# Layer-0 linear attention: the key sum over token tiles moves from TensorE accumulation to GpSimd adds, and the residual keep step shifts by one trip

A Trainium2 kernel in raw Bass, reviewed for correctness before it was run.

## The reference

~~~python
import numpy as np
import jax
import jax.numpy as jnp
def _softmax(x, axis=-1):
    return jax.nn.softmax(x, axis=axis)
def _gelu(x):
    return jax.nn.gelu(x, approximate=True)
def _silu(x):
    return jax.nn.silu(x)
def _sigmoid(x):
    return jax.nn.sigmoid(x)
def _layernorm(x, axis=-1, eps=1e-05):
    m = jnp.mean(x, axis=axis, keepdims=True)
    v = jnp.var(x, axis=axis, keepdims=True)
    return (x - m) / jnp.sqrt(v + eps)
def _scatter_add(tgt, idx, src, axis=0):
    return tgt.at[idx].add(src)
def _segment_sum(src, seg, n):
    return jax.ops.segment_sum(src, seg, n)
kernel_name = 'mk_seq_postln_d2_jaxref_r8_9c2f17'
def setup_inputs(seed: int=0):
    np.random.seed(seed)
    _w = jnp.asarray
    def _L0_attn_setup():
        import jax, jax.numpy as jnp
        import numpy as np
        H = 16
        KVH = 4
        D = 128
        HID = 256
        EPS = 1e-06
        GROUPS = H // KVH
        def elu_plus_one(x):
            return jax.nn.elu(x) + 1.0
        def _repeat_kv(x, b, s):
            x = x.reshape(b, s, KVH, 1, D)
            x = jnp.broadcast_to(x, (b, s, KVH, GROUPS, D))
            return x.reshape(b, s, H * D)
        def _split_heads(x, b, s, nh):
            return x.reshape(b, s, nh, D).transpose(0, 2, 1, 3)
        key = jax.random.key(seed)
        ks = jax.random.split(key, 8)
        s = 0.02
        return {'hidden_states': jax.random.normal(ks[0], (2, 512, HID), jnp.float32), 'Wq': jax.random.normal(ks[1], (H * D, HID), jnp.float32) * s, 'bq': jnp.zeros((H * D,), jnp.float32), 'Wk': jax.random.normal(ks[2], (KVH * D, HID), jnp.float32) * s, 'bk': jnp.zeros((KVH * D,), jnp.float32), 'Wv': jax.random.normal(ks[3], (KVH * D, HID), jnp.float32) * s, 'bv': jnp.zeros((KVH * D,), jnp.float32), 'Wo': jax.random.normal(ks[4], (HID, H * D), jnp.float32) * s}
    _L0_attn_in = _L0_attn_setup()
    def _L0_ffn_setup():
        import jax, jax.numpy as jnp
        import numpy as np
        B, T, D = (4, 128, 256)
        N, S, H = (8, 8, 8)
        ETA = 1.0
        key = jax.random.key(seed)
        ks = jax.random.split(key, 9)
        return {'x': jax.random.normal(ks[0], (B, T, D), jnp.float32), 'select_weight': jax.random.normal(ks[1], (N, D, S), jnp.float32) / D, 'select_mean_diff': jax.random.normal(ks[2], (N, D), jnp.float32) / D, 'imp_center': jax.random.normal(ks[3], (N,), jnp.float32), 'imp_slope': jax.random.normal(ks[4], (N,), jnp.float32) * 5.0, 'lora_update': jax.random.normal(ks[5], (N, D, H), jnp.float32) * 0.02, 'lora_degen': jax.random.normal(ks[6], (N, D, H), jnp.float32) * 0.02, 'bias_w': jax.random.normal(ks[7], (N, D), jnp.float32) * 0.02, 'debias_w': jax.random.normal(ks[8], (N, D), jnp.float32) * 0.02}
    _L0_ffn_in = _L0_ffn_setup()
    def _L1_attn_setup():
        import jax, jax.numpy as jnp
        import numpy as np
        D_MODEL = 256
        NUM_HEADS = 16
        HEAD_DIM = D_MODEL // NUM_HEADS
        key = jax.random.key(seed)
        ks = jax.random.split(key, 6)
        B, T = (4, 256)
        x = jax.random.normal(ks[0], (B, T, D_MODEL), dtype=jnp.float32)
        s = 1.0 / np.sqrt(D_MODEL)
        Wq = jax.random.normal(ks[1], (D_MODEL, D_MODEL), dtype=jnp.float32) * s
        Wk = jax.random.normal(ks[2], (D_MODEL, D_MODEL), dtype=jnp.float32) * s
        Wv = jax.random.normal(ks[3], (D_MODEL, D_MODEL), dtype=jnp.float32) * s
        Wo = jax.random.normal(ks[4], (D_MODEL, D_MODEL), dtype=jnp.float32) * s
        bo = jax.random.normal(ks[5], (D_MODEL,), dtype=jnp.float32) * 0.01
        return {'x': x, 'Wq': Wq, 'Wk': Wk, 'Wv': Wv, 'Wo': Wo, 'bo': bo}
    _L1_attn_in = _L1_attn_setup()
    def _L1_ffn_setup():
        import jax, jax.numpy as jnp
        import numpy as np
        B, S, H = (4, 256, 256)
        E = 8
        F = H // E
        TOPK = 2
        LORA_R = 16
        LORA_SCALE = 1.0
        key = jax.random.key(seed)
        ks = jax.random.split(key, 7)
        x = jax.random.normal(ks[0], (B, S, H), dtype=jnp.float32)
        G = jax.random.normal(ks[1], (H, E), dtype=jnp.float32)
        gate_w = jax.random.normal(ks[2], (E, F, H), dtype=jnp.float32) * np.float32(np.sqrt(2.0 / H))
        up_w = jax.random.normal(ks[3], (E, F, H), dtype=jnp.float32) * np.float32(np.sqrt(2.0 / H))
        down_w = jax.random.normal(ks[4], (E, H, F), dtype=jnp.float32) * np.float32(np.sqrt(2.0 / F))
        lora_A = jax.random.normal(ks[5], (E, LORA_R, H), dtype=jnp.float32) * np.float32(np.sqrt(2.0 / H))
        lora_B = jax.random.normal(ks[6], (E, H, LORA_R), dtype=jnp.float32) * np.float32(np.sqrt(2.0 / LORA_R))
        return {'x': x, 'G': G, 'gate_w': gate_w, 'up_w': up_w, 'down_w': down_w, 'lora_A': lora_A, 'lora_B': lora_B}
    _L1_ffn_in = _L1_ffn_setup()
    _d = {'L0_attn_hidden_states': _L0_attn_in['hidden_states'], 'L0_attn_Wq': _L0_attn_in['Wq'], 'L0_attn_bq': _L0_attn_in['bq'], 'L0_attn_Wk': _L0_attn_in['Wk'], 'L0_attn_bk': _L0_attn_in['bk'], 'L0_attn_Wv': _L0_attn_in['Wv'], 'L0_attn_bv': _L0_attn_in['bv'], 'L0_attn_Wo': _L0_attn_in['Wo'], 'L0_ffn_select_weight': _L0_ffn_in['select_weight'], 'L0_ffn_select_mean_diff': _L0_ffn_in['select_mean_diff'], 'L0_ffn_imp_center': _L0_ffn_in['imp_center'], 'L0_ffn_imp_slope': _L0_ffn_in['imp_slope'], 'L0_ffn_lora_update': _L0_ffn_in['lora_update'], 'L0_ffn_lora_degen': _L0_ffn_in['lora_degen'], 'L0_ffn_bias_w': _L0_ffn_in['bias_w'], 'L0_ffn_debias_w': _L0_ffn_in['debias_w'], 'L1_attn_Wq': _L1_attn_in['Wq'], 'L1_attn_Wk': _L1_attn_in['Wk'], 'L1_attn_Wv': _L1_attn_in['Wv'], 'L1_attn_Wo': _L1_attn_in['Wo'], 'L1_attn_bo': _L1_attn_in['bo'], 'L1_ffn_G': _L1_ffn_in['G'], 'L1_ffn_gate_w': _L1_ffn_in['gate_w'], 'L1_ffn_up_w': _L1_ffn_in['up_w'], 'L1_ffn_down_w': _L1_ffn_in['down_w'], 'L1_ffn_lora_A': _L1_ffn_in['lora_A'], 'L1_ffn_lora_B': _L1_ffn_in['lora_B']}
    _x0 = _d['L0_attn_hidden_states']
    _d['L0_attn_hidden_states'] = jax.random.normal(jax.random.fold_in(jax.random.key(seed), 1), (4, 512, 256), dtype=_x0.dtype)
    del _x0
    return _d
def reference(L0_attn_hidden_states, L0_attn_Wq, L0_attn_bq, L0_attn_Wk, L0_attn_bk, L0_attn_Wv, L0_attn_bv, L0_attn_Wo, L0_ffn_select_weight, L0_ffn_select_mean_diff, L0_ffn_imp_center, L0_ffn_imp_slope, L0_ffn_lora_update, L0_ffn_lora_degen, L0_ffn_bias_w, L0_ffn_debias_w, L1_attn_Wq, L1_attn_Wk, L1_attn_Wv, L1_attn_Wo, L1_attn_bo, L1_ffn_G, L1_ffn_gate_w, L1_ffn_up_w, L1_ffn_down_w, L1_ffn_lora_A, L1_ffn_lora_B):
    def _L0_attn_ref(hidden_states, Wq, bq, Wk, bk, Wv, bv, Wo):
        import jax, jax.numpy as jnp
        import numpy as np
        H = 16
        KVH = 4
        D = 128
        HID = 256
        EPS = 1e-06
        GROUPS = H // KVH
        def elu_plus_one(x):
            return jax.nn.elu(x) + 1.0
        def _repeat_kv(x, b, s):
            x = x.reshape(b, s, KVH, 1, D)
            x = jnp.broadcast_to(x, (b, s, KVH, GROUPS, D))
            return x.reshape(b, s, H * D)
        def _split_heads(x, b, s, nh):
            return x.reshape(b, s, nh, D).transpose(0, 2, 1, 3)
        b, s, _ = hidden_states.shape
        q = hidden_states @ Wq.T + bq
        k = hidden_states @ Wk.T + bk
        v = hidden_states @ Wv.T + bv
        k = _repeat_kv(k, b, s)
        v = _repeat_kv(v, b, s)
        q = _split_heads(q, b, s, H)
        k = _split_heads(k, b, s, H)
        v = _split_heads(v, b, s, H)
        sq = elu_plus_one(q)
        sk = elu_plus_one(k)
        kv = jnp.einsum('bhsd,bhse->bhde', sk, v)
        qkv = jnp.einsum('bhsd,bhde->bhse', sq, kv)
        k_sum = sk.sum(axis=2)
        norm = jnp.einsum('bhsd,bhd->bhs', sq, k_sum)
        attn = qkv / (norm[..., None] + EPS)
        attn = attn.transpose(0, 2, 1, 3).reshape(b, s, H * D)
        return attn @ Wo.T
    def _L0_ffn_ref(x, select_weight, select_mean_diff, imp_center, imp_slope, lora_update, lora_degen, bias_w, debias_w):
        import jax, jax.numpy as jnp
        import numpy as np
        B, T, D = (4, 128, 256)
        N, S, H = (8, 8, 8)
        ETA = 1.0
        x_diff = x[:, None, :, :] - select_mean_diff[None, :, None, :]
        x_diff = x_diff / jnp.linalg.norm(x_diff, axis=3, keepdims=True)
        cont = jnp.einsum('nds,bntd->bnts', select_weight, x_diff) ** 2
        score = cont.sum(axis=-1)
        gate = jax.nn.sigmoid(imp_slope[None, :, None] * (score - imp_center[None, :, None]))
        sel_scale = gate.max(axis=1)[..., None]
        sel_idx = gate.argmax(axis=1)
        debias = jnp.take(debias_w, sel_idx, axis=0)
        bias = jnp.take(bias_w, sel_idx, axis=0)
        upd = jnp.take(lora_update, sel_idx, axis=0)
        dgn = jnp.take(lora_degen, sel_idx, axis=0)
        x_debias = x - debias
        mod_x = jnp.einsum('btdh,btd->bth', upd, x_debias)
        degen_up = jnp.einsum('btdh,bth->btd', dgn, mod_x)
        mod_x_bias = ETA * (bias + degen_up)
        return (1.0 - sel_scale) * x + sel_scale * mod_x_bias
    def _L1_attn_ref(x, Wq, Wk, Wv, Wo, bo):
        import jax, jax.numpy as jnp
        import numpy as np
        D_MODEL = 256
        NUM_HEADS = 16
        HEAD_DIM = D_MODEL // NUM_HEADS
        B, T, D = x.shape
        H, hd = (NUM_HEADS, HEAD_DIM)
        q = (x @ Wq).reshape(B, T, H, hd).transpose(0, 2, 1, 3)
        k = (x @ Wk).reshape(B, T, H, hd).transpose(0, 2, 1, 3)
        v = (x @ Wv).reshape(B, T, H, hd).transpose(0, 2, 1, 3)
        logits = jnp.einsum('bhqd,bhkd->bhqk', q, k) / jnp.sqrt(jnp.float32(hd))
        weights = jax.nn.softmax(logits, axis=-1)
        ctx = jnp.einsum('bhqk,bhkd->bhqd', weights, v)
        ctx = jnp.transpose(ctx, (0, 1, 3, 2)).reshape(B, T, D)
        return ctx @ Wo + bo
    def _L1_ffn_ref(x, G, gate_w, up_w, down_w, lora_A, lora_B):
        import jax, jax.numpy as jnp
        import numpy as np
        B, S, H = (4, 256, 256)
        E = 8
        F = H // E
        TOPK = 2
        LORA_R = 16
        LORA_SCALE = 1.0
        scores = jax.nn.softmax(jnp.einsum('bsh,he->bse', x, G), axis=-1)
        value, indices = jax.lax.top_k(scores, TOPK)
        onehot = jax.nn.one_hot(indices, E, dtype=value.dtype)
        w = jnp.einsum('bsk,bske->bse', value, onehot)
        gate = jax.nn.silu(jnp.einsum('bsh,efh->bsef', x, gate_w))
        up = jnp.einsum('bsh,efh->bsef', x, up_w)
        gated = gate * up
        out = jnp.einsum('bsef,bse,ehf->bsh', gated, w, down_w)
        lr = jnp.einsum('bsh,erh->bser', x, lora_A)
        out = out + LORA_SCALE * jnp.einsum('bser,bse,ehr->bsh', lr, w, lora_B)
        return out
    x = L0_attn_hidden_states
    x = _layernorm(x + _L0_attn_ref(x, L0_attn_Wq, L0_attn_bq, L0_attn_Wk, L0_attn_bk, L0_attn_Wv, L0_attn_bv, L0_attn_Wo), axis=-1)
    x = _layernorm(x + _L0_ffn_ref(x, L0_ffn_select_weight, L0_ffn_select_mean_diff, L0_ffn_imp_center, L0_ffn_imp_slope, L0_ffn_lora_update, L0_ffn_lora_degen, L0_ffn_bias_w, L0_ffn_debias_w), axis=-1)
    x = _layernorm(x + _L1_attn_ref(x, L1_attn_Wq, L1_attn_Wk, L1_attn_Wv, L1_attn_Wo, L1_attn_bo), axis=-1)
    x = _layernorm(x + _L1_ffn_ref(x, L1_ffn_G, L1_ffn_gate_w, L1_ffn_up_w, L1_ffn_down_w, L1_ffn_lora_A, L1_ffn_lora_B), axis=-1)
    return x
_drawn_inputs = setup_inputs
def setup_inputs(seed=0):
    import zlib
    import numpy as np
    out = dict(_drawn_inputs(seed))
    spreads = {'L0_attn_bq': (0.0, 2.0), 'L0_attn_bk': (0.0, 2.0), 'L0_attn_bv': (0.0, 0.1)}
    factors = {'L0_attn_Wq': 49.291,
     'L0_attn_Wk': 34.366,
     'L0_ffn_select_weight': 64.0,
     'L0_ffn_select_mean_diff': 64.0,
     'L0_ffn_debias_w': 27.904}
    for name, (base, spread) in spreads.items():
        noise = np.random.default_rng([zlib.crc32(name.encode()), seed]).standard_normal(out[name].shape)
        drawn = base * np.exp(spread * noise) if base else spread * noise
        out[name] = jnp.asarray(drawn.astype(out[name].dtype))
    for name, factor in factors.items():
        out[name] = (out[name] * factor).astype(out[name].dtype)
    return out
~~~

## The kernel before

This version passed the check below.

Parts that the change does not touch are left out, as marked.

~~~python
from contextlib import ExitStack
import concourse.bass as bass
from concourse import mybir
F32 = mybir.dt.float32
F32R = mybir.dt.float32r
ALU = mybir.AluOpType
ACT = mybir.ActivationFunctionType
AX = mybir.AxisListType
P = 128
B, T, D = 4, 512, 256
KD = D // P
NT = T // P
LN_EPS = 1e-5
H0, G0, DH0 = 16, 4, 128
J0 = H0 // G0
DEN_EPS = 1e-6
ORDER0 = [(g, j) for j in range(J0) for g in range(G0)]
def split_passes(lhs_hi, lhs_lo, rhs_hi, rhs_lo):
    return [(lhs_lo, rhs_hi), (lhs_hi, rhs_lo), (lhs_hi, rhs_hi)]
def rows(x):
    return x.rearrange("b (c p h) d -> p (b c) (h d)", p=P, h=2)
def at_least(eng, sem, value):
    if not isinstance(value, int) or value > 0:
        eng.wait_ge(sem, value)
def tiles(x, b):
    return x[:, NT * b:NT * (b + 1), :] if isinstance(b, int) else x[:, bass.ds(NT * b, NT), :]
class Steps:
    def __init__(self, eng, sem, each, b):
        self.eng, self.sem, self.base, self.n = eng, sem, each * b, 0
    def __call__(self, *instructions):
        for ins in instructions:
            self.n += 1
            ins.then_inc(self.sem, 1)
        self.eng.wait_ge(self.sem, self.base + self.n)
MERGE_STEPS = 4
def merge_stats(dve, step, bn, tmp, mean_neg, var):
    half_n = D // 2
    mean_e, m2_e, mean_o, m2_o = (bn[:, :, i:i + 1] for i in (1, 2, 4, 5))
    dist, m2, dist2 = (tmp[:, :, i:i + 1] for i in range(3))
    step(dve.tensor_tensor(dist, mean_e, mean_o, ALU.subtract),
         dve.scalar_tensor_tensor(out=m2, in0=m2_e, scalar=2 * half_n * LN_EPS, in1=m2_o, op0=ALU.add, op1=ALU.add))
    step(dve.scalar_tensor_tensor(out=mean_neg, in0=dist, scalar=0.5, in1=mean_e, op0=ALU.mult, op1=ALU.subtract),
         dve.scalar_tensor_tensor(out=dist2, in0=dist, scalar=0.25, in1=dist, op0=ALU.mult, op1=ALU.mult))
    return dve.scalar_tensor_tensor(out=var, in0=m2, scalar=1 / (2 * half_n), in1=dist2, op0=ALU.mult, op1=ALU.add)
def layer0_attention(nc, a, xs, stats):
    with ExitStack() as ctx:
        def sb(name, shape, dt=F32):
            return ctx.enter_context(nc.sbuf_tensor(name, [P] + shape, dt))
        def ps(name):
            return ctx.enter_context(nc.psum_tensor(name, [P, 512], F32))
        def sem(name):
            return ctx.enter_context(nc.semaphore(name))
        wkv_hi, wkv_lo = sb("wkv_hi", [KD, 1024], F32R), sb("wkv_lo", [KD, 1024], F32R)
        wq_hi, wq_lo = sb("wq_hi", [KD, H0 * DH0], F32R), sb("wq_lo", [KD, H0 * DH0], F32R)
        wo = sb("wo0", [H0, D])
        bq, bq1, bq_neg = sb("bq", [H0]), sb("bq1", [H0]), sb("bq_neg", [H0])
        bk, bv = sb("bk", [512]), sb("bv", [512])
        ones = sb("ones0", [1])
        part_c, part_m = sb("part_c", [1]), sb("part_m", [1])
        pick_raw, pick = sb("pick_raw", [H0]), sb("pick", [H0], F32R)
        xT = sb("xT", [KD, T])
        xT_hi, xT_lo = sb("xT_hi", [KD, T], F32R), sb("xT_lo", [KD, T], F32R)
        zk, ek = sb("zk", [2, 512]), sb("ek", [2, 512])
        sk, v = sb("sk", [NT, 512]), sb("v0", [NT, 512])
        kvT = sb("kvT", [512])
        ksel = sb("ksel", [G0, J0, 32])
        eq = sb("eq", [3, T])
        sq = sb("sq", [H0, T])
        stage = sq[:, 0:12, :].rearrange("p (s c) n -> p s (c n)", s=3)
        den, rn = sb("den", [T]), sb("rn", [T])
        rn_c, rn_parts = sb("rn_c", [T], F32R), sb("rn_parts", [2, T], F32R)
        m_hi, m_lo = sb("m_hi", [4, 2 * D], F32R), sb("m_lo", [4, 2 * D], F32R)
        s_hi, s_lo = sb("s_hi", [2, T], F32R), sb("s_lo", [2, T], F32R)
        res = sb("res", [NT, D])
        bn, bn_tmp = sb("bn0", [NT, 6]), sb("bn0_tmp", [NT, 3])
        bank_a = [ps("bank_a0"), ps("bank_a1")]
        bank_q = [ps(f"bank_q{i}") for i in range(3)]
        bank_n = ps("bank_n")
        bank_y = ctx.enter_context(nc.psum_tensor("bank_y", [P, 2, 512], F32))
        bank_y4 = bank_y[:, :, :].rearrange("p a (t n) -> p (a t) n", t=2)
        ones_in, kv_bias_in, small_in = sem("ones_in"), sem("kv_bias_in"), sem("small_in")
        wo_in, x_in, xT_in = sem("wo_in"), sem("x_in"), sem("xT_in")
        stage_in = [sem(f"stage_in{s}") for s in range(3)]
        w_hi_ready, w_lo_ready = sem("w_hi_ready"), sem("w_lo_ready")
        setup_done = sem("setup_done")
        xT_hi_ready, xT_lo_ready = sem("xT_hi_ready"), sem("xT_lo_ready")
        k_done, v_done = sem("k_done"), sem("v_done")
        zk_ready, v_ready, ek_ready = sem("zk_ready"), sem("v_ready"), sem("ek_ready")
        ek_capped, sk_ready = sem("ek_capped"), sem("sk_ready")
        kvT_done, ksum_done, kvT_ready, ksel_ready = sem("kvT_done"), sem("ksum_done"), sem("kvT_ready"), sem("ksel_ready")
        q_done, eq_ready, eq_capped, sq_ready = sem("q_done"), sem("eq_ready"), sem("eq_capped"), sem("sq_ready")
        norm_done, den_ready, rn_ready, rn_c_ready, parts_ready = (
            sem("norm_done"), sem("den_ready"), sem("rn_ready"), sem("rn_c_ready"), sem("parts_ready"))
        m_done, m_hi_ready, m_lo_ready = sem("m_done"), sem("m_hi_ready"), sem("m_lo_ready")
        bc_done, scaled, s_hi_ready = sem("bc_done"), sem("scaled"), sem("s_hi_ready")
        s_lo_ready = [sem("s_lo_ready_even"), sem("s_lo_ready_odd")]
        y_done, res_ready, res_kept = sem("y_done"), sem("res_ready"), sem("res_kept")
        bn_ready, merge_step, stats_ready = sem("bn_ready"), sem("merge_step"), sem("stats_ready")
        W_STAGES = [("kv", None), ("q", 0), ("q", 1)]
        N_SMALL = 4
        PARTS_AT = 10
        MAP_AT = (4, 6, 14, 15)
        def w_parts(s):
            kind, k = W_STAGES[s]
            if kind == "kv":
                return wkv_hi[:, :, :].rearrange("p k n -> p (k n)"), wkv_lo[:, :, :].rearrange("p k n -> p (k n)")
            return wq_hi[:, k, :], wq_lo[:, k, :]
        block = ctx.enter_context(nc.Block())
        @block.sync
        def _(sp):
            sp.dma_start(stage[:, 0, :], a["wkvT0"]).then_inc(stage_in[0], 16)
            sp.dma_start(xT[:, :, :], a["xT"][:, 0]).then_inc(xT_in, 16)
            sp.dma_start(ones[:, :], a["ones"]).then_inc(ones_in, 16)
            for dst, name in ((bk, "bk"), (bv, "bv")):
                sp.dma_start(dst[:, :], a[name]).then_inc(kv_bias_in, 16)
            for k in range(KD):
                sp.dma_start(stage[:, 1 + k, :], a["wqT0"][:, k]).then_inc(stage_in[1 + k], 16)
            for dst, name in ((bq, "bq"), (pick_raw, "pick"), (part_c, "part_c"),
                              (part_m, "part_m")):
                sp.dma_start(dst[:, :], a[name]).then_inc(small_in, 16)
            sp.dma_start(wo[:, :, :], a["woT0"]).then_inc(wo_in, 16)
            sp.dma_start(xs[:, :, :].rearrange("p (c h) d -> p c (h d)", h=2), rows(a["x"])).then_inc(x_in, 16)
            with sp.Fori(0, B - 1) as b:
                after = sp.snap(b + 1)
                sp.wait_ge(xT_hi_ready, after)
                sp.wait_ge(xT_lo_ready, after)
                sp.dma_start(xT[:, :, :], a["xT"][:, bass.ds(after, 1)].rearrange("p o k n -> p (o k) n")).then_inc(xT_in, 16)
        @block.gpsimd
        def _(pool):
            pool.memset(ksel[:, :, :, :], 0.0).then_inc(setup_done, 1)
            def scaled_lo(b, n):
                pool.wait_ge(s_hi_ready, H0 * b + n + 1)
                at_least(pool, s_lo_ready[1], H0 // 2 * b + n // 2)
                pool.tensor_tensor(s_lo[:, 1, :], sq[:, n, :], s_hi[:, 1, :].bitcast(F32), ALU.subtract).then_inc(s_lo_ready[1], 1)
            def keep(b):
                pool.wait_ge(res_ready, b + 1)
                pool.wait_ge(s_lo_ready[1], H0 // 2 * (b + 1))
                pool.tensor_copy(tiles(xs, b), res[:, :, :]).then_inc(res_kept, 1)
            def body(b):
                for n in range(1, H0, 2):
                    if n == 1:
                        at_least(pool, res_kept, b)
                    scaled_lo(b, n)
                keep(b)
            body(0)
            with pool.Fori(1, B) as b:
                body(b)
        @block.tensor
        def _(pe):
            def key_value(b, t):
                tok = slice(t * P, (t + 1) * P)
                for part, (bank, done) in enumerate(((bank_a[0], k_done), (bank_a[1], v_done))):
                    if t == 0:
                        at_least(pe, m_lo_ready, 8 * b)
                    else:
                        pe.wait_ge((zk_ready, v_ready)[part], NT * b + t)
                    cols = slice(part * 512, (part + 1) * 512)
                    n = 0
                    for k in range(KD):
                        for lhs, rhs in split_passes(xT_hi[:, k, tok], xT_lo[:, k, tok], wkv_hi[:, k, cols], wkv_lo[:, k, cols]):
                            mm = pe.matmul(bank[:, :], lhs, rhs, start=n == 0, stop=n == 3 * KD - 1)
                            n += 1
                    mm.then_inc(done, 1)
            def state(b):
                pe.wait_ge(ones_in, 16)
                pe.wait_ge(v_ready, NT * b + NT)
                pe.wait_ge(sk_ready, NT * b + NT)
                for g in range(G0):
                    hd = slice(g * DH0, (g + 1) * DH0)
                    for t in range(NT):
                        mm = pe.matmul(bank_a[0][:, hd], v[:, t, hd], sk[:, t, hd], start=t == 0, stop=t == NT - 1)
                mm.then_inc(kvT_done, 1)
                for g in range(G0):
                    hd = slice(g * DH0, (g + 1) * DH0)
                    for t in range(NT):
                        mm = pe.matmul(bank_a[1][:, g:g + 1], sk[:, t, hd], ones[:, :], start=t == 0, stop=t == NT - 1)
                mm.then_inc(ksum_done, 1)
            def query(b, n):
                g, j = ORDER0[n]
                hd = slice((J0 * g + j) * DH0, (J0 * g + j + 1) * DH0)
                if n < 3:
                    at_least(pe, scaled, H0 * b)
                else:
                    pe.wait_ge(sq_ready, H0 * b + n - 2)
                i = 0
                for k in range(KD):
                    for lhs, rhs in split_passes(wq_hi[:, k, hd], wq_lo[:, k, hd], xT_hi[:, k, :], xT_lo[:, k, :]):
                        mm = pe.matmul(bank_q[n % 3][:, :], lhs, rhs, start=i == 0, stop=i == 3 * KD - 1)
                        i += 1
                mm.then_inc(q_done, 1)
            def norm(b, j):
                if j == 0:
                    pe.wait_ge(ksel_ready, b + 1)
                if j % 2 == 0:
                    at_least(pe, den_ready, 2 * b + j // 2)
                pe.wait_ge(sq_ready, H0 * b + G0 * (j + 1))
                for g in range(G0):
                    mm = pe.matmul(bank_n[32 * g:32 * g + 32, :], ksel[:, g, j, :], sq[:, G0 * j + g, :],
                                   start=j % 2 == 0, stop=j % 2 == 1)
                if j % 2 == 1:
                    mm.then_inc(norm_done, 1)
            def output_map(b, p):
                if p == 0:
                    pe.wait_ge(kvT_ready, b + 1)
                elif p == 1:
                    pe.wait_ge(ksel_ready, b + 1)
                else:
                    pe.wait_ge(m_lo_ready, 8 * b + p - 1)
                for i in range(2):
                    g, j = ORDER0[2 * p + i]
                    mm = pe.matmul(bank_a[p % 2][:, i * D:(i + 1) * D], kvT[:, g * DH0:(g + 1) * DH0], wo[:, J0 * g + j, :],
                                   start=True, stop=True)
                mm.then_inc(m_done, 1)
            def factor(b, n):
                g, j = ORDER0[n]
                h = J0 * g + j
                if n % (H0 // 2) == 0:
                    pe.wait_ge(parts_ready, 2 * b + n // (H0 // 2) + 1)
                if n < 3:
                    pe.wait_ge(sq_ready, H0 * b + H0 + n - 2)
                else:
                    pe.wait_ge(scaled, H0 * b + n - 2)
                pe.matmul(bank_q[(H0 + n) % 3][:, :], pick[:, h:h + 1].broadcast_to([P, P]), rn_parts[:, n // (H0 // 2), :],
                          start=True, stop=True).then_inc(bc_done, 1)
            def project(b, n):
                if n == 0:
# ... lines 227 to 231 left out
                m = (n // 2) % 4
                cols = slice((n % 2) * D, (n % 2 + 1) * D)
                for t in range(NT):
                    tok = slice(t * P, (t + 1) * P)
                    for i, (lhs, rhs) in enumerate(split_passes(s_hi[:, n % 2, tok], s_lo[:, n % 2, tok], m_hi[:, m, cols], m_lo[:, m, cols])):
                        mm = pe.matmul(bank_y4[:, t, :], lhs, rhs,
                                       start=n == 0 and i == 0 and t % 2 == 0, stop=n == H0 - 1 and i == 2,
                                       skip_group_check=True)
                mm.then_inc(y_done, 1)
            pe.wait_ge(w_lo_ready, 1)
            pe.wait_ge(w_hi_ready, 1)
            def body(b, first):
# ... lines 244 to 266 left out
                for n in range(H0):
# ... lines 268 to 270 left out
                    if n % 2 == 1 and n < 8:
                        output_map(b, 4 + n // 2)
            body(0, True)
            with pe.Fori(1, B) as b:
                body(b, False)
        @block.scalar
        def _(act):
# ... lines 278 to 281 left out
            def map_hi(b, p):
                act.wait_ge(m_done, 8 * b + p + 1)
                at_least(act, y_done, H0 * b + max(0, 2 * (p - 4) + 2))
                act.activation(m_hi[:, p % 4, :], bank_a[p % 2][:, :], ACT.Copy).then_inc(m_hi_ready, 1)
            def factor_hi(b, half_):
                act.wait_ge(rn_ready, 2 * (2 * b + half_ + 1))
# ... lines 288 to 306 left out
            def body(b, first, more):
                for t in range(NT):
                    act.wait_ge(zk_ready, NT * b + t + 1)
                    at_least(act, sk_ready, NT * b + max(0, t - 1))
                    act.activation(ek[:, t % 2, :], zk[:, t % 2, :], ACT.Relu, scale=-1.0).then_inc(ek_capped, 1)
                    act.wait_ge(ek_capped, NT * b + t + 1)
# ... lines 313 to 320 left out
                at_least(act, m_done, 8 * b)
                act.activation(kvT[:, :], bank_a[0][:, :], ACT.Copy).then_inc(kvT_ready, 1)
                for n in range(3, H0):
                    query_exp(b, n)
# ... lines 325 to 339 left out
            split_x(0)
            body(0, True, True)
            with act.Fori(1, B - 1) as b:
                body(b, False, True)
            body(B - 1, False, False)
        @block.vector
        def _(dve):
# ... lines 347 to 350 left out
            def finish_key(b, t):
                dve.wait_ge(ek_ready, NT * b + t + 1)
                dve.scalar_tensor_tensor(out=sk[:, t, :], in0=zk[:, t % 2, :], scalar=1.0, in1=ek[:, t % 2, :],
                                         op0=ALU.add, op1=ALU.max).then_inc(sk_ready, 1)
            def split_weights(s):
                dve.wait_ge(w_hi_ready, s + 1)
                hi, lo = w_parts(s)
                dve.tensor_tensor(lo, stage[:, s, :], hi.bitcast(F32), ALU.subtract).then_inc(w_lo_ready, 1)
            def key_value(b, last):
                for t in range(NT):
                    if t == 0:
                        at_least(dve, ksum_done, b)
                    else:
                        at_least(dve, sk_ready, NT * b + max(0, t - 1))
                    dve.wait_ge(k_done, NT * b + t + 1)
                    dve.tensor_tensor(zk[:, t % 2, :], bank_a[0][:, :], bk[:, :], ALU.add).then_inc(zk_ready, 1)
                    dve.wait_ge(v_done, NT * b + t + 1)
                    dve.tensor_tensor(v[:, t, :], bank_a[1][:, :], bv[:, :], ALU.add).then_inc(v_ready, 1)
                    if t > 0:
                        finish_key(b, t - 1)
                    if t == 1 and last:
                        residual(b - 1)
                    if t == 3 and not last:
                        split_weights(1)
                finish_key(b, NT - 1)
            def query(b, n):
# ... lines 377 to 379 left out
                dve.scalar_tensor_tensor(out=sq[:, n, :], in0=bank_q[n % 3][:, :], scalar=bq1[:, h:h + 1], in1=eq[:, n % 3, :],
                                         op0=ALU.add, op1=ALU.max).then_inc(sq_ready, 1)
            def map_lo(b, p):
                dve.wait_ge(m_hi_ready, 8 * b + p + 1)
                dve.tensor_tensor(m_lo[:, p % 4, :], bank_a[p % 2][:, :], m_hi[:, p % 4, :].bitcast(F32), ALU.subtract).then_inc(m_lo_ready, 1)
            def scaled_lo(b, n):
                dve.wait_ge(s_hi_ready, H0 * b + n + 1)
                dve.wait_ge(scaled, H0 * b + n + 1)
                dve.tensor_tensor(s_lo[:, 0, :], sq[:, n, :], s_hi[:, 0, :].bitcast(F32), ALU.subtract).then_inc(s_lo_ready[0], 1)
            def invert(b, half_):
                dve.wait_ge(norm_done, 2 * b + half_ + 1)
                dve.tensor_scalar(den[:, :], bank_n[:, :], DEN_EPS, None, ALU.add).then_inc(den_ready, 1)
            def invert_tokens(b, half_, i):
                dve.wait_ge(den_ready, 2 * b + half_ + 1)
                tok = slice(i * T // 2, (i + 1) * T // 2)
                dve.reciprocal(rn[:, tok], den[:, tok]).then_inc(rn_ready, 1)
            def parts(b, half_):
                dve.wait_ge(rn_c_ready, 2 * b + half_ + 1)
                at_least(dve, bc_done, H0 * b)
                dve.scalar_tensor_tensor(out=rn_parts[:, half_, :], in0=rn[:, :], scalar=part_m[:, 0:1], in1=rn_c[:, :].bitcast(F32),
                                         op0=ALU.mult, op1=ALU.add).then_inc(parts_ready, 1)
            def residual(b):
                dve.wait_ge(y_done, H0 * (b + 1))
                at_least(dve, res_kept, b)
                dve.wait_ge(x_in, 16)
                dve.tensor_tensor(res[:, :, :], bank_y4, tiles(xs, b), ALU.add).then_inc(res_ready, 1)
            def residual_stats(b):
                dve.wait_ge(res_ready, b + 1)
# ... lines 408 to 410 left out
                merge_stats(dve, Steps(dve, merge_step, MERGE_STEPS, b), bn, bn_tmp,
                            tiles(stats, b)[:, :, 0:1], tiles(stats, b)[:, :, 1:2]).then_inc(stats_ready, 1)
            def body(b, last, more):
                key_value(b, last)
                if not last:
                    split_weights(2)
                    dve.wait_ge(setup_done, 4)
# ... lines 418 to 421 left out
                for n in range(3):
                    query(b, n)
                dve.wait_ge(ksum_done, b + 1)
                at_least(dve, norm_done, 2 * b)
                for g in range(G0):
                    dst = ksel[:, g, :, :].rearrange("p j c -> p (j c)")
                    for r in range(2):
                        cp = dve.tensor_copy(dst[:, 4 * r:4 * r + 3 * 33 + 1:33], bank_a[1][:, g:g + 1].broadcast_to([P, J0]))
                cp.then_inc(ksel_ready, 1)
                for n in range(3, H0):
                    query(b, n)
                    if n == 7 and last:
                        residual_stats(b - 1)
                    if n == PARTS_AT:
# ... lines 436 to 459 left out
            dve.wait_ge(kv_bias_in, 32)
            body(0, False, True)
            with dve.Fori(1, B - 1) as b:
                body(b, True, True)
            body(B - 1, True, False)
            residual(B - 1)
            residual_stats(B - 1)
# ... lines 467 to 469 left out
Z_MIN = -85.0
H1, DH1 = 16, 16
SCALE1 = DH1 ** -0.5
ROWS_S = 3 * DH1
ROWS_ST = ROWS_S + 2
SUBS = 16
LEAD = 6
SLOTS = 8
E1, F1, R1 = 8, 32, 16
WA = E1 * F1 + E1 * R1
WB = E1 * F1
W1 = WA + WB + E1
def tile(x, b, t):
    return x[:, NT * b + t, :] if isinstance(b, int) else x[:, bass.ds(NT * b + t, 1), :].rearrange("p o n -> p (o n)")
def by_tile(x):
    return x[:, :].rearrange("p (t o) -> p t o", o=1)
# ... lines 486 to 489 left out
def update_attention_experts(nc, a, xs, stats, out):
    with ExitStack() as ctx:
        def sb(name, shape, dt=F32, parts=P):
            return ctx.enter_context(nc.sbuf_tensor(name, [parts] + shape, dt))
        def sem(name):
            return ctx.enter_context(nc.semaphore(name))
        ident, ones = sb("ident", [P]), sb("ones1", [P])
        fw, md = sb("fw", [KD, W0]), sb("md", [KD, 2 * E0])
        fprod, fconst = sb("fprod", [KD, W0]), sb("fconst", [W0])
# ... lines 499 to 509 left out
        gt = {n: sb(f"gt_{n}", [NT, E0]) for n in (
            "score", "dist", "rdist", "rel", "cent", "z", "zc", "e", "e1", "gate", "eq", "key", "pick", "w")}
        gmax, kmax, keep = sb("gmax", [NT]), sb("kmax", [NT]), sb("keep", [NT])
        hm = sb("hm", [NT, U0])
        hmT = sb("hmT", [T], parts=U0)
# ... lines 515 to 536 left out
        scratch = nc.dram_tensor("scratch_qk", (4, 2, DH1, P // DH1, T), F32, kind="Internal").ap()
        side = ctx.enter_context(nc.psum_tensor("side", [P, 2, 512], F32))
        side4 = side[:, :, :].rearrange("p a (t n) -> p (a t) n", t=2)
        bank_s = [ctx.enter_context(nc.psum_tensor(f"bank_s{i}", [P, 512], F32)) for i in range(2)]
        bank_st = [ctx.enter_context(nc.psum_tensor(f"bank_st{i}", [P, 512], F32)) for i in range(2)]
        bank_c = ctx.enter_context(nc.psum_tensor("bank_c", [P, 512], F32))
        bank_t = ctx.enter_context(nc.psum_tensor("bank_t", [P, 512], F32))
# ... lines 544 to 570 left out
        CONSTS = [(ident, "ident"), (ones, "ones_pp"), (fw, "fw"), (md, "md"), (slope, "slope"), (center, "center"),
                  (rank, "rank"), (down0, "down0"), (wo, "wo1"), (bo, "bo")]
        def whole(t):
            return t[tuple(slice(None) for _ in t.shape)]
        block = ctx.enter_context(nc.Block())
        @block.sync
        def _(sp):
# ... lines 578 to 582 left out
            def load_stack(b, half_):
                heads = slice(8 * half_, 8 * half_ + 8)
                for stack, i, pair_rows, single_rows in ((qs, 2 * half_, 0, 2 * DH1), (ks, 2 * half_ + 1, DH1, 0)):
                    sp.wait_ge(scratch_out[i % 2], 64 * b + 32 * (half_ + 1))
# ... lines 587 to 593 left out
            def store(b):
                sp.wait_ge(x_ready[4], NT * (b + 1))
                dst = out.rearrange("b (c p h) d -> b p c (h d)", p=P, h=2)
                dst = dst[b] if isinstance(b, int) else dst[bass.ds(b, 1)].rearrange("o p c n -> (o p) c n")
                sp.dma_start(dst, xk[:, :, :].rearrange("p (c h) d -> p c (h d)", h=2)).then_inc(stored, 16)
            def body(b, front, back):
# ... lines 600 to 609 left out
                if back:
                    store(b - 1)
                else:
                    sp.wait_ge(st_done, 64 * (b + 1))
            sp.dma_start(raw[:, 0:KD * 3 * D], a["wqkv1"]).then_inc(raw_in[0], 16)
# ... lines 615 to 622 left out
            shift(0, 0)
            body(0, True, False)
            with sp.Fori(1, B - 1) as b:
                body(b, True, True)
            body(B - 1, False, True)
            store(B - 1)
            sp.wait_ge(stored, 16 * B + 16)
        @block.gpsimd
        def _(pool):
            def rstd(i, b):
                pool.wait_ge(var_ready[i], b + 1)
                pool.tensor_tensor(ln[i]["rstd"][:, :], ln[i]["var"][:, :], half[:, 0:NT], ALU.pow).then_inc(rstd_ready[i], 1)
                pool.wait_ge(rstd_ready[i], b + 1)
                pool.tensor_tensor(ln[i]["shift"][:, :], ln[i]["mean_neg"][:, :], ln[i]["rstd"][:, :], ALU.mult).then_inc(shift_ready[i], 1)
            def keep_x2(b):
                pool.wait_ge(x2T_done, b + 1)
                pool.tensor_tensor(tiles(xs, b), xf[:, :, :], over_tiles(bo[:, :]), ALU.add).then_inc(x2_kept, 1)
            def body(b, front, back):
                if back:
# ... lines 642 to 645 left out
                if back:
                    rstd(4, b - 1)
            pool.memset(half[:, :], -0.5).then_inc(half_ready, 1)
            pool.wait_ge(half_ready, 1)
            pool.tensor_tensor(rstd1[:, :].rearrange("p (t o) -> p t o", o=1), stats[:, :, 1:2], half[:, :].rearrange("p (t o) -> p t o", o=1), ALU.pow).then_inc(rstd1_ready, 1)
            pool.wait_ge(rstd1_ready, 1)
            pool.memset(v[:, :, :, :], 0.0).then_inc(zeros_ready, 1)
            pool.wait_ge(zeros_ready, 1)
            pool.memset(v[:, :, :, DH1:DH1 + 1], 1.0).then_inc(v_ones_ready, 1)
            pool.wait_ge(v_ones_ready, 1)
            pool.memset(ks[32:64, :, :].bitcast(F32), 1.0).then_inc(k_ones_ready, 1)
            pool.wait_ge(k_ones_ready, 1)
            pool.wait_ge(consts_in, 16 * len(CONSTS))
            rstd(2, 0)
            keep_x2(0)
            body(0, True, False)
            with pool.Fori(1, B - 1) as b:
                body(b, True, True)
            body(B - 1, False, True)
            rstd(3, B - 1)
            rstd(4, B - 1)
        @block.tensor
        def _(pe):
# ... lines 669 to 689 left out
            def update(b):
                pe.wait_ge(hmT_ready, b + 1)
                for t in range(NT):
                    mm = pe.matmul(side4[:, t, :], hmT[:, t * P:(t + 1) * P], down0[:, :], start=True, stop=True)
                mm.then_inc(up_done, 1)
            def turn_x2(b, after):
# ... lines 696 to 698 left out
            def query_key(b, parts):
# ... lines 700 to 702 left out
                for i in parts:
                    if i >= 2:
                        pe.wait_ge(qk_lo_ready, 4 * b + i - 1)
                    first = (i % 2) * D + (i // 2) * P
                    cols = slice(first, first + P)
                    n = 0
                    for k in range(KD):
# ... lines 710 to 713 left out
            def value(b):
                for i in range(2):
                    for t in (2 * i, 2 * i + 1):
                        tok = slice(t * P, (t + 1) * P)
                        n = 0
                        for k in range(KD):
# ... lines 720 to 723 left out
            def score(b, h, t):
# ... lines 725 to 728 left out
                pe.matmul(bank_s[u % 2][:, :], qs[0:ROWS_S, h, t * P:(t + 1) * P], ks[0:ROWS_S, h, :],
                          start=True, stop=True).then_inc(s_done, 1)
            def turn_max(b, g, after):
                pe.wait_ge(max_ready, 64 * b + 16 * (g + 1))
# ... lines 733 to 736 left out
            def turned_score(b, s, j):
# ... lines 738 to 742 left out
                pe.matmul(bank_st[u % 2][:, :], ks[0:ROWS_ST, h, kt * P:(kt + 1) * P], qs[0:ROWS_ST, h, :],
                          start=True, stop=True).then_inc(st_done, 1)
            def context(b, s):
                g, kt = divmod(s, 4)
# ... lines 747 to 785 left out
            def turn_logits(b):
                pe.wait_ge(lgT_ready, b + 1)
                for t in range(NT):
                    mm = pe.matmul(bank_t[:, t * E1:(t + 1) * E1], lgT[:, t * P:(t + 1) * P], ident[0:E1, 0:E1], start=True, stop=True)
                mm.then_inc(lg_done, 1)
            def expert_in(b, t, after):
                at_least(pe, *after)
                tok = slice(t * P, (t + 1) * P)
                for i, cols in enumerate((slice(0, WA), slice(WA, WA + WB))):
                    n = 0
                    for k in range(KD):
# ... lines 797 to 800 left out
            def turn_hidden(b, thirds):
                if 0 in thirds:
                    pe.wait_ge(hid_ready, NT * (b + 1))
                else:
                    pe.wait_ge(hidT_ready, 2 * b + 1)
                for c in thirds:
# ... lines 807 to 822 left out
            def body(b, front, back):
                for s in range(SUBS):
# ... lines 825 to 833 left out
                    if s in (5, 9, 13):
                        turn_context(b, s // 4 - 1, after=(rel_ready, b) if s == 9 and back else (sh_lo_ready, 4 * b + s // 4 + 1))
                    if s in (2, 6, 10):
                        turn_max(b, s // 4 + 1, after=(cx_ready, 4 * b + s // 4))
# ... lines 838 to 843 left out
                    if s == 3 and back:
                        out_project(b - 1, after=(pr_ready, b + 2) if front else (v_ready, 2 * (b + 1)))
                    if s == 4 and front:
                        turn_hm(b + 1, after=(r3_ready, b) if back else (pr_ready, b + 2))
                    if s == 5 and front:
                        update(b + 1)
                    if s == 6 and back:
                        turn_x3(b - 1, after=(r2_ready, NT * (b + 2)) if front else (r3_ready, b))
                    if s == 7 and front:
                        turn_x2(b + 1, after=(x3T_lo_ready, b) if back else (r2_ready, NT * (b + 2)))
                    if s == 7 and back:
                        route(b - 1, after=(sh_lo_ready, 4 * b + 3))
# ... lines 856 to 868 left out
                    if s == 9 and back:
                        expert_in(b - 1, 0, after=(qk_lo_ready, 4 * (b + 2)) if front else (x3T_lo_ready, b))
                    if s in (10, 11) and back:
                        expert_in(b - 1, s - 9, after=(hid_ready, NT * (b - 1) + s - 9))
# ... lines 873 to 876 left out
            for k in range(KD):
                mm = pe.matmul(bank_t[:, 0:W0], ones[:, :], fprod[:, k, :], start=k == 0, stop=k == KD - 1)
            mm.then_inc(fsum_done, 1)
            turn_x1(0, after=(r3_ready, 0))
# ... lines 881 to 1044 left out
        def _(dve):
            def normalize_x1(b):
                if not isinstance(b, int) or b > 0:
                    dve.wait_ge(x2_kept, b)
                for t in range(NT):
                    dve.tensor_scalar(xf[:, t, :], tile(xs, b, t), tile(stats, b, t)[:, 0:1],
                                      rstd1[:, NT * b + t:NT * b + t + 1] if isinstance(b, int) else rstd1[:, bass.ds(NT * b + t, 1)],
                                      ALU.add, ALU.mult).then_inc(x1_ready, 1)
            def first_max(step, values, key, eq, mask, top, ktop):
                step(dve.tensor_reduce(top[:, :], values, AX.X, ALU.max))
# ... lines 1055 to 1058 left out
            GATE_STEPS = (6, 9)
# ... lines 1060 to 1097 left out
            def add_update(b):
                dve.wait_ge(up_done, b + 1)
                for t in range(NT):
                    dve.scalar_tensor_tensor(out=xf[:, t, :], in0=xf[:, t, :], scalar=keep[:, t:t + 1], in1=side4[:, t, :],
                                             op0=ALU.mult, op1=ALU.add).then_inc(r2_ready, 1)
            def x2T_rest(b):
                dve.wait_ge(x2T_hi_ready, b + 1)
# ... lines 1105 to 1118 left out
            def maxima(b, h, ts):
# ... lines 1120 to 1122 left out
                for t in ts:
                    u = 4 * h + t
                    dve.wait_ge(s_done, 64 * b + u + 1)
                    dve.tensor_reduce(nmax[:, g, t, j:j + 1], bank_s[u % 2][:, :], AX.X, ALU.max, negate=True).then_inc(max_ready, 1)
            def shift_lo(b, g):
                dve.wait_ge(sh_hi_ready, 4 * b + g + 1)
# ... lines 1129 to 1140 left out
            def add_attention(b):
                dve.wait_ge(wo_done, b + 1)
                dve.wait_ge(x2_kept, b + 1)
                dve.wait_ge(stored, 16 * b + 16)
                dve.tensor_tensor(xk[:, :, :], side4, tiles(xs, b), ALU.add).then_inc(r3_ready, 1)
            def x3T_rest(b):
                dve.wait_ge(x3T_hi_ready, b + 1)
                dve.tensor_tensor(x3T_lo[:, :, :], side[:, :, :], x3T_hi[:, :, :].bitcast(F32), ALU.subtract).then_inc(x3T_lo_ready, 1)
            def hidden(b, t):
# ... lines 1150 to 1157 left out
                dve.scalar_tensor_tensor(out=sg[:, :], in0=th[:, t % 2, :], scalar=1.0, in1=side[:, 0, 0:E1 * F1],
                                         op0=ALU.add, op1=ALU.mult).then_inc(sg_ready, 1)
                dve.wait_ge(uw_ready, NT * b + t + 1)
                dve.wait_ge(sg_ready, NT * b + t + 1)
                dve.tensor_tensor(hid[:, t, 0:E1 * F1], uw[:, :], sg[:, :], ALU.mult).then_inc(hid_ready, 1)
            ROUTE_STEPS = (1, 8, 7)
# ... lines 1164 to 1187 left out
            def add_experts(b):
                dve.wait_ge(down_done, b + 1)
                dve.tensor_tensor(xk[:, :, :], side4, xk[:, :, :], ALU.add).then_inc(r4_ready, 1)
            def pair(b, s, ts, front):
                if s + LEAD < H1:
# ... lines 1193 to 1288 left out
def program(nc, a, out):
    with ExitStack() as ctx:
        xs = ctx.enter_context(nc.sbuf_tensor("xs", [P, B * NT, D], F32))
        stats = ctx.enter_context(nc.sbuf_tensor("stats", [P, B * NT, 2], F32))
# ... lines 1293 to 1337 left out
def kernel(**inputs):
# ... lines 1339 to 1343 left out
    aps = {k: nc.dram_tensor(f"in_{k}", v.shape, F32, kind="ExternalInput").ap() for k, v in arrays.items()}
    out = nc.dram_tensor("out", (B, T, D), F32, kind="ExternalOutput").ap()
# ... lines 1346 to 1349 left out
~~~

## The change

The normaliser needs the sum of the feature-mapped keys over all 512 tokens. Four fp32 matmuls per key group against a column of ones used to accumulate it. GpSimd now adds the four token tiles of `sk` into a new buffer `sk_sum` as VectorE finishes them, which leaves TensorE one matmul per group. So that GpSimd is free when the keys arrive, its copy of the previous batch's residual, `keep(b - 1)`, moves from the end of the previous trip to just after `sum_keys(b)`.

~~~diff
--- before.py
+++ after.py
@@ -61,8 +61,9 @@
         xT = sb("xT", [KD, T])
         xT_hi, xT_lo = sb("xT_hi", [KD, T], F32R), sb("xT_lo", [KD, T], F32R)
         zk, ek = sb("zk", [2, 512]), sb("ek", [2, 512])
         sk, v = sb("sk", [NT, 512]), sb("v0", [NT, 512])
+        sk_sum = sb("sk_sum", [512])
         kvT = sb("kvT", [512])
         ksel = sb("ksel", [G0, J0, 32])
         eq = sb("eq", [3, T])
         sq = sb("sq", [H0, T])
@@ -86,8 +87,9 @@
         xT_hi_ready, xT_lo_ready = sem("xT_hi_ready"), sem("xT_lo_ready")
         k_done, v_done = sem("k_done"), sem("v_done")
         zk_ready, v_ready, ek_ready = sem("zk_ready"), sem("v_ready"), sem("ek_ready")
         ek_capped, sk_ready = sem("ek_capped"), sem("sk_ready")
+        sk_sum_step = sem("sk_sum_step")
         kvT_done, ksum_done, kvT_ready, ksel_ready = sem("kvT_done"), sem("ksum_done"), sem("kvT_ready"), sem("ksel_ready")
         q_done, eq_ready, eq_capped, sq_ready = sem("q_done"), sem("eq_ready"), sem("eq_capped"), sem("sq_ready")
         norm_done, den_ready, rn_ready, rn_c_ready, parts_ready = (
             sem("norm_done"), sem("den_ready"), sem("rn_ready"), sem("rn_c_ready"), sem("parts_ready"))
@@ -135,17 +137,27 @@
             def keep(b):
                 pool.wait_ge(res_ready, b + 1)
                 pool.wait_ge(s_lo_ready[1], H0 // 2 * (b + 1))
                 pool.tensor_copy(tiles(xs, b), res[:, :, :]).then_inc(res_kept, 1)
-            def body(b):
+            def sum_keys(b):
+                at_least(pool, ksum_done, b)
+                for t in range(1, NT):
+                    pool.wait_ge(sk_ready, NT * b + t + 1)
+                    at_least(pool, sk_sum_step, (NT - 1) * b + t - 1)
+                    pool.tensor_tensor(sk_sum[:, :], sk[:, 0, :] if t == 1 else sk_sum[:, :], sk[:, t, :], ALU.add).then_inc(sk_sum_step, 1)
+            def body(b, last):
+                sum_keys(b)
+                if last:
+                    keep(b - 1)
+                pool.wait_ge(sk_sum_step, (NT - 1) * (b + 1))
                 for n in range(1, H0, 2):
                     if n == 1:
                         at_least(pool, res_kept, b)
                     scaled_lo(b, n)
-                keep(b)
-            body(0)
+            body(0, False)
             with pool.Fori(1, B) as b:
-                body(b)
+                body(b, True)
+            keep(B - 1)
         @block.tensor
         def _(pe):
             def key_value(b, t):
                 tok = slice(t * P, (t + 1) * P)
@@ -169,12 +181,11 @@
                     hd = slice(g * DH0, (g + 1) * DH0)
                     for t in range(NT):
                         mm = pe.matmul(bank_a[0][:, hd], v[:, t, hd], sk[:, t, hd], start=t == 0, stop=t == NT - 1)
                 mm.then_inc(kvT_done, 1)
+                pe.wait_ge(sk_sum_step, (NT - 1) * (b + 1))
                 for g in range(G0):
-                    hd = slice(g * DH0, (g + 1) * DH0)
-                    for t in range(NT):
-                        mm = pe.matmul(bank_a[1][:, g:g + 1], sk[:, t, hd], ones[:, :], start=t == 0, stop=t == NT - 1)
+                    mm = pe.matmul(bank_a[1][:, g:g + 1], sk_sum[:, g * DH0:(g + 1) * DH0], ones[:, :], start=True, stop=True)
                 mm.then_inc(ksum_done, 1)
             def query(b, n):
                 g, j = ORDER0[n]
                 hd = slice((J0 * g + j) * DH0, (J0 * g + j + 1) * DH0)
~~~

## The check

The check is the build for the chip, then a run in the instruction-level simulator with its race detector on. The run must end, and the outputs must be finite and agree with the reference within bounds. The ways it can end:

A. it passes
B. a data race: two accesses to the same memory (SBUF, PSUM or DRAM) that nothing orders, a PSUM bank conflict among them
C. a semaphore race: a wait that different increments can meet, or an increment or clear that is not ordered with a wait and can change what the wait sees
D. deadlock or hang: instructions wait on each other for ever, whether the build finds the cycle, the simulator stops, or the run times out
E. NaN or inf turns up in an output or on the way
F. wrong values: finite, but they differ from the reference by more than the check allows
G. a read of memory that was never written or still holds another tile's data, or an access out of bounds
H. the build refuses the kernel: no space, an operand or instruction that the hardware rules do not allow, or a check of the builder such as low-precision accumulation
I. the chip stops the program with an error

## The review, before the run

**`sk_sum`, the new buffer.** GpSimd is the only writer and TensorE the only other reader.
- Read after write: `pe.wait_ge(sk_sum_step, (NT - 1) * (b + 1))`. There are three increments per trip, so the targets are 3, 6, 9, 12, each reached only after the third add of that trip.
- Write after read: `at_least(pool, ksum_done, b)` holds the first add of trip b until TensorE's last sum matmul of trip b-1. GpSimd therefore cannot run ahead and satisfy a later wait early.
- In-place chain: before add t, GpSimd waits for `sk_sum_step` at 3b + t - 1. This gives nothing, 1, 2 on trip 0 and 3, 4, 5 on trip 1. The first add reads `sk[:, 0, :]`, so `sk_sum` is never read before it is written.

**`sk`, now with a second reader.** For t = 1 the wait is `sk_ready >= 4b + 2`, which covers tiles 0 and 1. The later waits are 4b + 3 and 4b + 4, and only `finish_key` increments the semaphore, in VectorE order.

VectorE overwrites `sk` only after `at_least(dve, ksum_done, b)` at t = 0. That increment follows TensorE's wait for all three GpSimd adds. GpSimd's reads are thus ordered before the overwrite through TensorE, and the `kvT` matmuls' reads precede it in TensorE order as before.

**PSUM `bank_a[1]`.** `v_ready >= 4b + 4` still guarantees that VectorE has left the bank. Each group is a single matmul with `start=True, stop=True` into its own column. By the Trainium skill's "PSUM — Partial Sum Buffer", a start clears the bits of the bank and not its data, so columns finished earlier survive. The old code also started four groups one after another in this bank.

**Deadlock, the largest suspicion.** TensorE's `state(b)` now waits for GpSimd, which must first finish `scaled_lo(b-1, 15)`.
- VectorE runs `residual(b - 1)` at t = 1 of `key_value(b)`, which waits for `y_done` at 16b. Only afterwards does it produce `v` tiles 2 and 3, which `state(b)` already required.
- So every projection of b-1, and every `s_lo` it consumes, precedes `state(b)`. GpSimd is free by then.
- `sum_keys(b)` needs `finish_key(b, 1..3)`. None of these waits for the delayed keep: `residual(b-1)` needs `res_kept >= b-1`, which `keep(b-2)` supplied in GpSimd's trip b-1.
- `keep(b-1)` needs `res_ready >= b`, issued before `finish_key(b, 1)`. No cycle is found.

**Keep counts.** Trips 1, 2, 3 run keeps 0, 1, 2, and the trailing `keep(B - 1)` runs keep 3, so there are four in total. VectorE's final `residual(B - 1)` needs `res_kept >= 3`, supplied in trip 3. `keep(3)` needs `res_ready >= 4` and `s_lo_ready[1] >= 32`, and both are reached. In `scaled_lo` at n = 1, the `res_kept >= b` wait is met by the keep just issued. The dynamic slice starts at 4(b-1), which is 0, 4, 8, all in range.

**Space.** The listed layer-0 tensors plus `xs` and `stats` take about 205,400 bytes per partition. `sk_sum` adds 2,048, giving about 207,450. The Trainium skill's "SBUF — State Buffer" gives about 208 KiB usable, or 212,992 bytes, so roughly 5.5 KB remain. One extra semaphore brings this phase to about 49.

**Operands and numerics.** All operands are fp32 in SBUF with 128 partitions. The stationary slice is [128, 128] and `ones` is [128, 1], with `ones_in` still awaited. Adding four positive fp32 tiles and then contracting only reorders the sum.

**Least trust.** The new TensorE dependence on GpSimd inside `state(b)` deserves the least, because part of TensorE's `body` is not shown. The VectorE ordering above closes it regardless of that body. The SBUF margin comes second.

Chances: A 93%, B 1.5%, C 1%, D 2%, E 0.3%, F 0.7%, G 0.3%, H 1%, I 0.2%.

Forecast: A.

## The result

The version passed the check.

## An earlier try

An earlier version of this change failed with a semaphore race:

~~~text
SemaphoreRace: Activation (I-1355) increments semaphore 111:setup_done from 1 to 2 and is not ordered after Pool (I-85)'s wait for it >= 1, which can be met by Pool (I-83) (incremented it to 1) and also by this update: on hardware the wait may pass after either.
~~~

From that version to this one:

~~~diff
--- before.py
+++ after.py
@@ -147,19 +147,18 @@
             def body(b, last):
                 sum_keys(b)
                 if last:
                     keep(b - 1)
                 pool.wait_ge(sk_sum_step, (NT - 1) * (b + 1))
                 for n in range(1, H0, 2):
                     if n == 1:
                         at_least(pool, res_kept, b)
                     scaled_lo(b, n)
-            pool.wait_ge(setup_done, 1)
             body(0, False)
             with pool.Fori(1, B) as b:
                 body(b, True)
             keep(B - 1)
         @block.tensor
         def _(pe):
             def key_value(b, t):
                 tok = slice(t * P, (t + 1) * P)
                 for part, (bank, done) in enumerate(((bank_a[0], k_done), (bank_a[1], v_done))):
~~~

## Which parts matter

Each of these was run through the same check:

- the change without its part at lines 173 to 176 (from `for g in range(G0):`) of the kernel before: passed the check

## Why

The earlier try decides the one place where this change is known to have gone wrong. It had `pool.wait_ge(setup_done, 1)` ahead of `body(0, False)`. GpSimd's memset of `ksel` increments `setup_done`, but so does Activation, and VectorE waits for 4. The tool said the wait for 1 "can be met by Pool (I-83)" and also by Activation's update, so passing it did not prove that the memset had finished. The fix was to delete the wait. That is sound because `sum_keys` touches `sk` and `sk_sum` and never `ksel`. VectorE, which later writes `ksel`, has its own `dve.wait_ge(setup_done, 4)`.

The new semaphore avoids that fault. Only GpSimd's adds increment `sk_sum_step`, three per trip. The waits inside the chain are 3b + t - 1, and the closing wait on GpSimd and the wait on TensorE are both `(NT - 1) * (b + 1)`. Those are 3, 6, 9 and 12 over the four trips. With one engine incrementing in a waited chain, each value has one meaning. A target of `NT * (b + 1)` would ask for 4 on the first trip, where only 3 come before `ksum_done` is needed for the next add, and it would hang (not run).

`sk_sum` is protected in both directions. TensorE waits for the third add before its matmuls. GpSimd waits `at_least(pool, ksum_done, b)` before the first add of trip b, so the old sums have been read. The printed code also orders this another way: the first add waits for `sk_ready` at 4b + 2, and VectorE raises that only after its own `at_least(dve, ksum_done, b)` at t = 0. So the line on GpSimd states directly an order that VectorE's wait already implies.

`sk` gained a reader. In this version GpSimd's reads precede the third increment, TensorE waits for that before the matmuls that raise `ksum_done`, and VectorE waits for `ksum_done` at t = 0 of its next trip before it writes `sk` again.

The moved keep holds by code order:
- On GpSimd, trip b runs `sum_keys(b)`, then `keep(b - 1)`, then the odd `scaled_lo` calls.
- On VectorE, trip b runs `finish_key(b, 0)`, `residual(b - 1)`, then `finish_key(b, 1)`.
- So the first `sk_ready` target, 4b + 2, comes after `residual(b - 1)`. Of the keeps, `residual(b - 1)` needs only `res_kept >= b - 1`, supplied by GpSimd's previous trip; its wait for `y_done` is on batch b - 1's projections.

Writing `keep(b)` at that spot would wait for `res_ready >= b + 1`. VectorE raises that only after all of batch b's projections, and those need the odd `s_lo` that GpSimd writes later in the same trip. That would be a deadlock (not run).

The run with the part at lines 173 to 176 left out also passed. The GpSimd adds and the shifted keep therefore pass the check without the reduced matmul loop, and the reduction is optional for correctness. Whether the added `pe.wait_ge(sk_sum_step, ...)` went out with it is not stated. If it did, `sk` must have been ordered by another path, probably through the odd `s_lo` chain, whose other waits are partly left out. That run therefore does not show that the TensorE wait can be dropped when `sk_sum` is actually read.

## On a chip

The pass says nothing about speed: the SBUF skill page says that a VectorE instruction with two SBUF inputs contends with a GpSimd instruction that reads SBUF, so the moved adds may stall one engine or the other. The GPSIMD page's warning about cores reading partitions another core wrote does not bite here, since each add stays on its own partitions and the code waits on `sk_sum_step` between adds. No chip run is shown.

## The review in hindsight

The forecast of A was right. The deciding step was the deadlock section: it put `residual(b - 1)` before `v` tiles 2 and 3 in VectorE's order, and so showed that the GpSimd adds which TensorE now waits for need nothing that `state(b)` did not already wait for. The counts for `sk_sum_step` and `res_kept` are correct.

One gap is real. The review never asked what stands between GpSimd's `ksel` memset and its first `sum_keys`, and never mentioned `setup_done`. That is where the earlier try failed. In this version the answer is short: no wait is there, and none is needed, because the adds do not touch `ksel`. Its doubt about the SBUF margin was worked out with numbers, and the build accepted the kernel.

## What to carry to other kernels

When work moves to another engine, give its progress a semaphore that only that engine increments, and count the waits per trip. A wait for a low count on a semaphore that several engines increment in no fixed order does not say which of them arrived; in the failed try the race detector rejected such a wait. Before adding such a wait, check whether the following work touches the guarded buffer at all.

When a step is shifted by one trip, list each engine's code order and check that what its wait needs is issued without it, and that the last trip's step still runs after the loop.
